# A change to a kernel

A Trainium2 kernel in raw Bass. Each change is traced through the code before it is run; then its result is given, and at the end why.

## The inputs

From the reference program:

~~~python
kernel_name = 'mk_flamingo_gated_d2_seqx_r8_9a86ac'
~~~

The reference program's inputs, by name, type and shape:

~~~text
x: float32 [4, 256, 256]
ctx_512: float32 [4, 256, 64]
g_xattn: float32 [2]
g_ffn: float32 [2]
L0_xattn_W0: float32 [8, 64, 32]
L0_xattn_a_self0: float32 [8, 32]
L0_xattn_a_neigh0: float32 [8, 32]
L0_xattn_b0: float32 [8, 32]
L0_xattn_W1: float32 [8, 256, 32]
L0_xattn_a_self1: float32 [8, 32]
L0_xattn_a_neigh1: float32 [8, 32]
L0_xattn_b1: float32 [8, 32]
L0_ffn_gate_w: float32 [704, 256]
L0_ffn_up_w: float32 [704, 256]
L0_ffn_down_w: float32 [256, 704]
L0_ffn_gate_s: float32 [704]
L0_ffn_up_s: float32 [704]
L0_ffn_down_s: float32 [256]
L1_xattn_Wq: float32 [64, 64]
L1_xattn_Wk: float32 [64, 64]
L1_xattn_gamma_raw: float32 []
L1_ffn_gate_w: float32 [8, 256]
L1_ffn_w1: float32 [8, 512, 256]
L1_ffn_w2: float32 [8, 256, 512]
L1_ffn_w3: float32 [8, 512, 256]
~~~

## The kernel

This version passes the check below. Parts that the changes do not touch are left out, as marked.

~~~python
from contextlib import ExitStack
import concourse.bass as bass
from concourse import mybir
F32, I32, U32 = mybir.dt.float32, mybir.dt.int32, mybir.dt.uint32
ALU = mybir.AluOpType
ACT = mybir.ActivationFunctionType
AX = mybir.AxisListType
P = 128
B, N, C = 4, 256, 256
T = B * N // P
D = 64
H, FO = 8, 32
WX = H * FO + 2 * H
INTER = 704
IT = -(-INTER // P)
E, F = 8, 512
# ... lines 17 to 23 left out
HT = T // 2
HN = HT * P
EPS = 1e-5
BIG = 1e10
LEAD, ULPS, LOGIT = 2e4, 2.0 ** -21, 2000.0
def rows(ap):
# ... lines 30 to 32 left out
    flat = ap if len(ap.shape) == 1 else ap.rearrange("a b -> (a b)")
    return flat.rearrange("(a n) -> a n", a=1).to_broadcast([P, n])
def build(nc, x_in, ctx_in, ctxT_in, g_xattn, g_ffn, gamma, w0_in, w0T_in, b0_in, w1_in, w1T_in, a_in, b1_in,
          gw_in, uw_in, dw_in, gs_in, us_in, ds_in, wq_in, wk_in, rg_in, e1_in, e3_in, e2_in,
          out, force_general=False):
    xn3_dram = nc.dram_tensor("xn3_rows", [B * N, C], F32, kind="Internal").ap()
    ctx = ExitStack()
    with ctx:
        def sb(name, shape, dt=F32):
            return ctx.enter_context(nc.sbuf_tensor(name, shape, dt))
        def sem(name):
            return ctx.enter_context(nc.semaphore(name))
        PS = ctx.enter_context(nc.psum_tensor("PS", [P, 8, 512], F32))
        ident = sb("ident", [P, P])
        ones = sb("ones", [P, P])
        before = sb("before", [P, P])
# ... lines 49 to 55 left out
        ctx_s = sb("ctx_s", [P, T, D])
        ctxT = sb("ctxT", [D, B * N])
        w0x = sb("w0x", [D, WX])
        w1x = sb("w1x", [P, 2, WX])
        b0 = sb("b0", [P, 2])
        b1 = sb("b1", [P, C])
        gates = sb("gates", [P, 5])
        tg = sb("tg", [P, 5])
        cc = sb("cc", [P, 4])
        e1 = sb("e1", [P, E * 1024])
        e3 = sb("e3", [P, E * 1024])
        e2 = sb("e2", [P, E * 1024])
        gw = e1[:, 5 * 1024:5 * 1024 + 2 * INTER].rearrange("p (k n) -> p k n", k=2)
        uw = e3[:, 5 * 1024:5 * 1024 + 2 * INTER].rearrange("p (k n) -> p k n", k=2)
        dw = e2[:, 5 * 1024:5 * 1024 + IT * C].rearrange("p (k n) -> p k n", k=IT)
        gs = sb("gs", [P, IT])
        us = sb("us", [P, IT])
        hgs = sb("hgs", [P, IT])
        cgu = sb("cgu", [P, IT])
        dsr = sb("dsr", [P, C])
        wq = sb("wq", [D, D])
# ... lines 77 to 90 stand in the diff
        xnT = sb("xnT", [P, 2, 2, HN])
        th = sb("th", [P, 2, F])
        wbuf = sb("wbuf", [P, 2, F])
        hT = sb("hT", [P, IT, HN])
# ... lines 95 to 100 stand in the diff
        a2 = sb("a2", [P, T, N])
        top8 = sb("top8", [P, 2, 8])
        rs = sb("rs", [P, 3, HT])
        stat = sb("stat", [P, HT, 6])
        mv = sb("mv", [P, HT, 2])
        veps = sb("veps", [P, HT])
        rstd = sb("rstd", [P, HT])
        top = sb("top", [P, HT, 8])
        good = sb("good", [P, HT + 2 * HT * 2 * H])
        gsm = sb("gsm", [P, 2 * HT * 2 * H])
# ... lines 111 to 124 stand in the diff
        idxf = sb("idxf", [P, T, 2])
        O = sb("O", [P, 2, T, E])
        Os = sb("Os", [P, T, E])
# ... lines 128 to 179 left out
        sim_copied = sem("sim_copied")
# ... lines 181 to 190 left out
        hotT_done = sem("hotT_done")
        hotT_copied = sem("hotT_copied")
        g0_done = sem("g0_done")
        g0_copied = sem("g0_copied")
        h0_done = sem("h0_done")
        h0_exp = sem("h0_exp")
        h0_ready = sem("h0_ready")
        feat_done = sem("feat_done")
        feat_copied = sem("feat_copied")
        out1_done = sem("out1_done")
        out1_read = sem("out1_read")
        out1_exp = sem("out1_exp")
        good_ready = sem("good_ready")
        graph_over = sem("graph_over")
        bad_counted = sem("bad_counted")
        flag_ready = sem("flag_ready")
# ... lines 207 to 242 left out
        y_done = sem("y_done")
        y_scaled = sem("y_scaled")
# ... lines 245 to 261 stand in the diff
        BATCH_STEPS = PRE_STEPS + MID_STEPS + POST_STEPS + 2 * H * HEAD_STEPS
        block = ctx.enter_context(nc.Block())
        @block.sync
        def _(sp):
            xv = x_in.rearrange("(t p) c -> p t c", p=P)
            sp.dma_start(x[:, 0:HT, :], xv[:, 0:HT, :]).then_inc(x_loaded[0], 16)
            sp.dma_start(ctxT[:, :], ctxT_in).then_inc(qk_loaded, 16)
            sp.dma_start(ctx_s[:, :, :], ctx_in.rearrange("(t p) d -> p t d", p=P)).then_inc(ctx_loaded, 16)
            sp.dma_start(w0x[:, 0:H * FO], w0_in).then_inc(gat_loaded, 16)
            sp.dma_start(w1x[:, :, 0:H * FO], w1_in.rearrange("(k p) n -> p k n", p=P)).then_inc(gat_loaded, 16)
            sp.dma_start(b0[:, :], b0_in).then_inc(gat_loaded, 16)
            sp.dma_start(b1[:, :], rows(b1_in)).then_inc(gat_loaded, 16)
# ... lines 274 to 282 left out
            sp.dma_start(dsr[:, :], rows(ds_in)).then_inc(ffn_loaded, 16)
            sp.dma_start(rg[:, :, :], rg_in.rearrange("(k p) n -> p k n", p=P)).then_inc(router_loaded, 16)
# ... lines 285 to 294 stand in the diff
                    load_expert(5)
                    load_expert(6)
                sp.wait_ge(x3_ready, h + 1)
                sp.dma_start(out.rearrange("(t p) c -> p t c", p=P)[:, h * HT:(h + 1) * HT, :],
                             xr[:, h * HT:(h + 1) * HT, :]).then_inc(out_stored, 16)
# ... lines 300 to 305 left out
        def _(pool):
            done = [0]
            def own(ins):
                done[0] += 1
                ins.then_inc(pool_done, 1)
                pool.wait_ge(pool_done, done[0])
            pool.memset(ones[:, :], 1.0).then_inc(consts, 1)
# ... lines 313 to 326 left out
            pool.memset(zc[:, 0:2 * C], 0.0).then_inc(consts, 1)
# ... lines 328 to 331 left out
            def gather(j, q):
                pool.tensor_copy(gidx[q][:, :], idsu[:, bass.ds(j, 1)]).then_inc(gidx_set, 1)
# ... lines 334 to 339 left out
            def scatter(j, q):
                pool.tensor_copy(sidx[q][:, :], idsu[:, bass.ds(j, 1)]).then_inc(sidx_set, 1)
# ... lines 342 to 344 left out
                pool.indirect_dma_start(
                    out=out, out_offset=bass.IndirectOffsetOnAxis(ap=sidx[q][:, 0:1], axis=0),
                    in_=yv[q], in_offset=None,
                    bounds_check=bound, oob_is_err=False, compute_op=ALU.add).then_inc(scattered[q], 16)
# ... lines 349 to 378 left out
        def _(act):
            copy = ACT.Copy
# ... lines 381 to 385 left out
            act.dma_start(avec, a_in.rearrange("l (k p) n -> p l k n", p=P)).then_inc(logits_loaded, 16)
            act.dma_start(w0T, w0T_in.rearrange("(k p) n -> p k n", p=P)).then_inc(logits_loaded, 16)
            act.dma_start(w1T, w1T_in.rearrange("(k p) n -> p k n", p=P)).then_inc(logits_loaded, 16)
            act.wait_ge(gates_loaded, 48)
            act.activation(tg[:, 0:4], gates[:, 0:4], ACT.Tanh)
            act.activation(tg[:, 4:5], gates[:, 4:5], ACT.Tanh, scale=0.5).then_inc(gates_tanh, 1)
            def sims(h):
                for q in range(2):
                    act.wait_ge(qk_done, q + 1)
                    act.activation(qk[0:D, q * 512:(q + 1) * 512].rearrange("p (a n) -> p a n", a=1),
                                   PS[0:D, q:q + 1, :], copy).then_inc(qk_copied, 1)
                for q in range(2):
                    act.wait_ge(qk_done, q + 3)
                    act.activation(zb[0:D, q * 512:(q + 1) * 512], PS[0:D, 2 + q, :], copy).then_inc(qk_copied, 1)
                for q in range(4):
                    act.wait_ge(sim_done, q + 1)
                    act.activation(sim[:, 2 * q:2 * q + 2, :], PS[:, q, :].rearrange("p (a n) -> p a n", a=2),
                                   copy, scale=1.0 / 16.0).then_inc(sim_copied, 1)
# ... lines 404 to 414 stand in the diff
                act.activation(a2[:, :, :], sim[:, :, :], ACT.Tanh, scale=0.5).then_inc(act_done, 1)
                act.wait_ge(act_done, 1)
                act.activation(a2[:, :, :], a2[:, :, :], copy, bias=1.0).then_inc(sig_ready, 1)
# ... lines 418 to 447 stand in the diff
                    start = b * BATCH_STEPS + 1
                    for at in (PRE_STEPS, PRE_STEPS + H * HEAD_STEPS + MID_STEPS):
                        with act.Fori(0, H) as hd:
                            act.wait_ge(sem_g, start + hd * HEAD_STEPS + (at + 6))
                            act.activation(gEa[:, 0, :], gEb[:, 0, :], ACT.Exp, bias=gnm[:, 0:1],
                                           accum_out=gsum[:, 0:1])
                            act.activation(gEa[:, 1, :], gEb[:, 1, :], ACT.Exp, bias=gnm[:, 1:2],
                                           accum_out=gsum[:, 1:2]).then_inc(sem_g, 1)
                        act.wait_ge(sem_g, start + (at + H * HEAD_STEPS + 2))
                        act.activation(gEb[:, :, :], gEa[:, :, :], ACT.Exp).then_inc(sem_g, 1)
                act.wait_ge(sem_g, 1 + 2 * BATCH_STEPS)
            def graph_check(h):
                act.wait_ge(flag_ready, h + 1)
# ... lines 461 to 463 left out
            def transposed(n):
                act.wait_ge(xnT_done, n + 1)
                if n >= 2:
                    act.wait_ge(ffn_u_done, IT * (n - 1))
                act.activation(xnT[:, n % 2, :, :], PS[:, 6:8, :], copy).then_inc(xnT_copied, 1)
            def ffn_norm(h):
                transposed(XT["ffn", h])
            def ffn_up(h, it):
# ... lines 472 to 478 left out
                act.activation(th[0:M, n % 2, :], PS[0:M, n % 2, :], ACT.Tanh,
                               scale=hgs[0:M, it:it + 1]).then_inc(ffn_tanh, 1)
            def router(h):
                transposed(XT["moe", h])
            steps = dict(sims=sims, logits=logits, sigmoids=sigmoids, graph_hot=graph_hot, graph_first=graph_first,
                         graph_hidden=graph_hidden, graph_feat=graph_feat, graph_out=graph_out,
                         graph_check=graph_check, ffn_norm=ffn_norm, ffn_up=ffn_up, router=router)
# ... lines 486 to 492 left out
            def copy_xgT(j, q):
                act.wait_ge(xgT_done, j + 1)
                act.activation(xgT[q], PS[:, 4, q * 256:(q + 1) * 256].rearrange("p (k n) -> p k n", k=2),
                               copy).then_inc(xgT_copied, 1)
# ... lines 497 to 499 left out
            def copy_hhT(j, q):
                act.wait_ge(hhT_done, j + 1)
                act.activation(hhT[q], PS[:, 5, :], copy).then_inc(hhT_copied, 1)
            def scale_y(j, q):
                act.wait_ge(y_done, j + 1)
                act.activation(yv[q], PS[:, 6 + q, 0:C], copy,
                               scale=coef[:, bass.ds(j, 1)]).then_inc(y_scaled, 1)
# ... lines 507 to 529 left out
        def _(dve):
            done = [0]
            def own(ins):
                done[0] += 1
                ins.then_inc(dve_done, 1)
                dve.wait_ge(dve_done, done[0])
# ... lines 536 to 541 left out
            def stats(src, n):
                for i in range(HT):
                    ins = dve.bn_stats(stat[:, i, :], src[:, i, :])
                own(ins)
                for i in range(HT):
                    ins = dve.bn_aggr(mv[:, i, :], stat[:, i, :])
                own(ins)
                dve.tensor_scalar(veps[:, :], mv[:, :, 1], EPS, None, ALU.add).then_inc(var_ready, 1)
                if n:
                    search(1)
                dve.wait_ge(rstd_ready, n + 1)
            def half(t, h):
                return t[:, h * HT:(h + 1) * HT, :]
            def thresholds():
                k = (TOPK - 1) % 8
                for t in range(0, T, 2):
                    removed = [None, None]
                    for r in range(ROUNDS):
# ... lines 560 to 565 left out
                        for q in range(2):
# ... lines 567 to 571 left out
                            else:
                                dve.scalar_tensor_tensor(out=a2[:, t + q, :], in0=sim[:, t + q, :],
                                                         scalar=top8[:, q, k:k + 1], in1=a2[:, t + q, :],
                                                         op0=ALU.is_ge, op1=ALU.mult).then_inc(a2_ready, 1)
# ... lines 576 to 578 left out
            def search(n):
                for _ in range(n):
                    if rounds_done[0] < ROUNDS * T // 2:
                        if rounds_done[0] == 0:
                            dve.wait_ge(sig_ready, 1)
                        if rounds_done[0] and rounds_done[0] % ROUNDS == 0:
                            dve.wait_ge(a2_ready, 2 * (rounds_done[0] // ROUNDS))
                        next(searching)
                        rounds_done[0] += 1
            def graph_hot(h):
                if h == 0:
                    dve.wait_ge(consts, CONSTS)
# ... lines 591 to 608 stand in the diff
                own(dve.tensor_scalar(good[:, 8:12], good[:, 4:8], ULPS, LEAD, ALU.mult, ALU.add))
                own(dve.tensor_tensor(good[:, 4:8], top[:, :, 0], top[:, :, 1], ALU.subtract))
                own(dve.tensor_tensor(good[:, 0:4], good[:, 4:8], good[:, 8:12], ALU.is_gt))
                if h == 0:
                    setup()
            def setup():
                dve.wait_ge(gates_tanh, 1)
                own(dve.tensor_scalar(cc[:, 0:1], tg[:, 4:5], 0.5, 0.5, ALU.mult, ALU.add))
                own(dve.tensor_scalar(cc[:, 1:2], cc[:, 0:1], -1.0, 1.0, ALU.mult, ALU.add))
                own(dve.tensor_tensor(cc[:, 2:3], cc[:, 1:2], tg[:, 1:2], ALU.mult))
                own(dve.tensor_scalar(cc[:, 3:4], cc[:, 0:1], tg[:, 1:2], 0.25, ALU.mult, ALU.mult))
                dve.wait_ge(ffn_loaded, 16 * 7)
                own(dve.tensor_scalar(hgs[:, :], gs[:, :], 0.5, None, ALU.mult))
                own(dve.tensor_tensor(cgu[:, :], hgs[:, :], us[:, :], ALU.mult))
# ... lines 623 to 634 stand in the diff
                dve.wait_ge(st0_copied, 1)
                n = HT * 2 * H
                own(dve.scalar_tensor_tensor(out=gsm[:, 0:n].rearrange("p (t n) -> p t n", t=HT),
# ... lines 638 to 644 stand in the diff
                dve.tensor_scalar(gmin[:, 1:2], gmin[:, 0:1], -1.0, 1.0 if not force_general else 2.0,
# ... lines 646 to 656 stand in the diff
                g = general[h]
                dve.memset(gnm[:, :], 0.0).then_inc(g, 1)
                def step(at, ins):
                    ins.then_inc(g, 1)
                def heads(start, at, b):
                    with dve.Fori(0, H) as hd:
                        k = start + hd * HEAD_STEPS + at
# ... lines 664 to 669 left out
                        for m in range(2):
                            ins = dve.tensor_scalar(gEa[:, m, :], PS[:, 6, 0:N],
                                                    gfeat[:, m, bass.ds(hd + H * FO, 1)], None, ALU.add)
                        ins.then_inc(g, 1)
                        dve.wait_ge(g, k + 3)
                        dve.scalar_tensor_tensor(out=gEb[:, :, :], in0=gEa[:, :, :], scalar=0.2, in1=gEa[:, :, :],
                                                 op0=ALU.mult, op1=ALU.max).then_inc(g, 1)
# ... lines 677 to 683 stand in the diff
                        dve.wait_ge(g, k + 7)
                        dve.reciprocal(grs[:, :], gsum[:, :]).then_inc(g, 1)
                        dve.wait_ge(g, k + 9)
                        dve.tensor_copy(gEb[:, :, :], PS[:, 7, :].rearrange("p (a b) -> p a b", a=2)).then_inc(g, 1)
                        dve.wait_ge(g, k + 11)
                        for m in range(2):
                            ins = dve.tensor_scalar(gout[:, m, bass.ds(hd * FO, FO)],
                                                    PS[:, 6, m * FO:(m + 1) * FO], grs[:, m:m + 1], None, ALU.mult)
                        ins.then_inc(g, 1)
                with dve.Fori(0, 2) as b:
                    start = b * BATCH_STEPS + 1
                    dve.wait_ge(g, start)
                    dve.tensor_copy(gctxT[:, :], ctxT[:, bass.ds(b * N + h * HN, N)]).then_inc(g, 1)
                    dve.wait_ge(g, start + 2)
                    dve.tensor_copy(gfeat[:, :, :], PS[:, 6:8, 0:WX]).then_inc(g, 1)
# ... lines 699 to 706 left out
                    dve.tensor_scalar(gEa[:, :, :], gEb[:, :, :], -1.0, None, ALU.add).then_inc(g, 1)
# ... lines 708 to 714 left out
                    dve.tensor_copy(gfeat[:, :, :], PS[:, 6:8, 0:WX]).then_inc(g, 1)
                    heads(start, PRE_STEPS + H * HEAD_STEPS + MID_STEPS, b)
                    k = start + (PRE_STEPS + 2 * H * HEAD_STEPS + MID_STEPS)
                    dve.wait_ge(g, k)
                    dve.tensor_tensor(gout[:, :, :], gout[:, :, :], b1[:, :].unsqueeze(1).to_broadcast([P, 2, C]),
                                      ALU.add).then_inc(g, 1)
                    dve.wait_ge(g, k + 1)
                    dve.tensor_scalar(gEa[:, :, :], gout[:, :, :], 0.0, None, ALU.min).then_inc(g, 1)
# ... lines 723 to 734 stand in the diff
                    general_path(h)
                add_graph(h)
            def normalise(h, n):
                stats(half(xr, h), n)
                for i in range(HT):
                    ins = dve.tensor_scalar(xn[:, i, :], xr[:, h * HT + i, :], mv[:, i, 0:1], rstd[:, i:i + 1],
                                            ALU.subtract, ALU.mult)
                return ins
            def ffn_norm(h):
                if h == 1:
                    dve.wait_ge(xnT_done, 1)
                normalise(h, LN["ffn", h]).then_inc(xn_ready, 1)
            def ffn_up(h, it):
# ... lines 748 to 750 left out
                own(dve.scalar_tensor_tensor(out=wbuf[0:M, n % 2, :], in0=th[0:M, n % 2, :], scalar=1.0,
                                             in1=PS[0:M, n % 2, :], op0=ALU.add, op1=ALU.mult))
                dve.wait_ge(ffn_u_done, n + 1)
                if h == 1:
                    dve.wait_ge(down_done, 1)
                dve.scalar_tensor_tensor(out=hT[0:M, it, :], in0=wbuf[0:M, n % 2, :], scalar=cgu[0:M, it:it + 1],
                                         in1=PS[0:M, 2 + n % 2, :], op0=ALU.mult, op1=ALU.mult)\
# ... lines 758 to 769 stand in the diff
                stats(half(xr, h), LN["attn", h])
                own(dve.tensor_scalar(rs[:, 0, :], rstd[:, :], cc[:, 2:3], None, ALU.mult))
                own(dve.scalar_tensor_tensor(out=rs[:, 1, :], in0=mv[:, :, 0], scalar=-1.0, in1=rs[:, 0, :],
                                             op0=ALU.mult, op1=ALU.mult))
                own(dve.tensor_scalar(rs[:, 2, :], rs[:, 0, :], 1.0, None, ALU.add))
                for i in range(HT):
                    ins = dve.tensor_scalar(xr[:, h * HT + i, :], xr[:, h * HT + i, :], rs[:, 2, i:i + 1],
# ... lines 777 to 779 left out
                xh = half(xr, h).rearrange("p t c -> p (t c)")
# ... lines 781 to 784 left out
            def router(h):
# ... lines 786 to 790 left out
                normalise(h, LN["moe", h]).then_inc(xn_ready, 1)
                dve.wait_ge(scores_done, h + 1)
                dve.tensor_copy(half(sc, h), PS[:, 6, 0:HT * E].rearrange("p (t e) -> p t e", t=HT))\
                   .then_inc(scores_read, 1)
                dve.wait_ge(scores_read, h + 1)
                for t in range(h * HT, (h + 1) * HT):
                    ins = dve.max(out=mx8[:, t, :], in_=sc[:, t, :])
                own(ins)
                for t in range(h * HT, (h + 1) * HT):
                    ins = dve.max_index(out=ix8[:, t, :], in_max=mx8[:, t, :], in_values=sc[:, t, :])
                own(ins)
            FILL = {}
            steps = dict(graph_hot=graph_hot, graph_hidden=graph_hidden,
                         graph_feat=graph_feat, graph_out=graph_out, graph_check=graph_check,
                         ffn_norm=ffn_norm, ffn_up=ffn_up, ffn_down=ffn_down, attn=attn, router=router)
            for stage in SCHEDULE:
                name, *at = stage
                if name in steps:
                    steps[name](*at)
                search(FILL.get(stage, 0))
# ... lines 811 to 815 left out
            dve.tensor_tensor(Os[:, :, :], O[:, 0], O[:, 1], ALU.add).then_inc(onehots_ready, 1)
# ... lines 817 to 847 left out
            dve.tensor_scalar(eoff[:, :], eblk[:, :], float(E - 1), 1024.0, ALU.min, ALU.mult).then_inc(eoff_ready, 1)
# ... lines 849 to 873 left out
            dve.tensor_tensor(idsu[:, :], PS[:, 6, NL:2 * NL], lst[:, :], ALU.add).then_inc(list_ready, 1)
            def gate(j, me):
                dve.wait_ge(silu_tanh, j + 1)
                dve.scalar_tensor_tensor(out=wbuf[:, me, :], in0=th[:, me, :], scalar=1.0, in1=PS[:, me, :],
                                         op0=ALU.add, op1=ALU.mult).then_inc(w_ready, 1)
                dve.wait_ge(w_ready, j + 1)
                dve.wait_ge(up3_done, j + 1)
                dve.tensor_tensor(hh[me], wbuf[:, me, :], PS[:, 2 + me, :], ALU.mult).then_inc(gated, 1)
# ... lines 882 to 892 left out
        def _(pe):
            def sims(h):
# ... lines 895 to 900 left out
                for t in range(T):
                    b = t // 2
                    mm = pe.matmul(PS[:, t // 2, (t % 2) * N:(t % 2 + 1) * N], qk[0:D, t * P:(t + 1) * P],
                                   zb[0:D, b * N:(b + 1) * N], start=True, stop=True)
                    if t % 2:
# ... lines 906 to 921 stand in the diff
                for b in range(2):
# ... lines 923 to 943 stand in the diff
                for i in range(HT):
# ... lines 945 to 951 stand in the diff
                pe.wait_ge(feat_copied, HT * (h + 1))
# ... lines 953 to 961 stand in the diff
                g = general[h]
                def heads(start, at):
                    with pe.Fori(0, H) as hd:
                        k = start + hd * HEAD_STEPS + at
                        pe.wait_ge(g, k + 1)
                        for m in range(2):
                            mm = pe.matmul(PS[:, 6, m * P:(m + 1) * P], ones[:, :], gD[:, m, :], start=True, stop=True)
# ... lines 969 to 981 left out
                with pe.Fori(0, 2) as b:
# ... lines 983 to 997 left out
                    for m in range(2):
                        for kk in range(2):
                            mm = pe.matmul(PS[:, 6 + m, 0:WX], gout[:, kk, m * P:(m + 1) * P], w1x[:, kk, :],
                                           start=(kk == 0), stop=(kk == 1))
                    mm.then_inc(g, 1)
                    heads(start, PRE_STEPS + H * HEAD_STEPS + MID_STEPS)
# ... lines 1004 to 1010 stand in the diff
                    general_path(h)
            def turn_tokens(n):
                pe.wait_ge(xn_ready, n + 1)
                for i in range(HT):
                    for k in range(2):
                        mm = pe.transpose(PS[:, 6 + k, i * P:(i + 1) * P], xn[:, i, k * P:(k + 1) * P], ident[:, :])
                mm.then_inc(xnT_done, 1)
            def ffn_norm(h):
                turn_tokens(XT["ffn", h])
                pe.wait_ge(xnT_copied, XT["ffn", h] + 1)
                if h == 0:
                    pe.wait_ge(ffn_loaded, 16 * 7)
                    pe.wait_ge(sim_copied, 4)
            def ffn_up(h, it):
# ... lines 1025 to 1033 left out
            def ffn_down(h):
                pe.wait_ge(ffn_h_ready, IT * (h + 1))
# ... lines 1036 to 1044 left out
            def attn(h):
# ... lines 1046 to 1058 left out
            def router(h):
# ... lines 1060 to 1067 left out
            steps = dict(sims=sims, logits=logits, graph_hot=graph_hot, graph_first=graph_first,
                         graph_hidden=graph_hidden, graph_feat=graph_feat, graph_out=graph_out,
                         graph_check=graph_check, ffn_norm=ffn_norm, ffn_up=ffn_up, ffn_down=ffn_down, attn=attn,
                         router=router)
# ... lines 1072 to 1092 left out
            pe.matmul(PS[:, 7, 0:1], ones[:, :], one8[:, 0:1], start=True, stop=True).then_inc(list_done, 1)
# ... lines 1094 to 1123 left out
            at = expert(0)
# ... lines 1125 to 1128 left out
            def pair(i, first=False):
                for q in range(2):
                    j = i * 2 + (1 + q)
                    me, other = (q + 1) % 2, q
                    at = expert(j)
# ... lines 1134 to 1197 left out
~~~

## The check

Each version is built for the chip and then run in the instruction-level simulator with its race detector on. The run must end, and the outputs must be finite and agree with the reference within bounds. A version can fail by a data race, a semaphore race, a deadlock, NaN or inf, wrong values, a read of memory that it has not written, or a refusal by the build. The simulator fills memory that was never written with NaN and refuses most reads of bytes that still belong to an earlier tile.

## Change 1, to the kernel above

~~~diff
--- before.py
+++ after.py
@@ -77,14 +77,14 @@
         wk = sb("wk", [D, D])
         rg = sb("rg", [P, 2, E])
         xr = x
-        mask = e1[:, 7 * 1024:8 * 1024].rearrange("p (t c) -> p t c", t=HT)
-        hot = e3[:, 7 * 1024:8 * 1024].rearrange("p (t c) -> p t c", t=HT)
-        hotT = e2[:, 7 * 1024:8 * 1024].rearrange("p (b m c) -> p b m c", b=2, m=2)
-        g0T = sb("g0T", [D, HN])
-        h0T = sb("h0T", [P, 2, HN])
-        feat = sb("feat", [P, HT, WX])
+        at = (7 * 1024, 3 * 1024)
+        mask = [e1[:, a:a + 1024].rearrange("p (t c) -> p t c", t=HT) for a in at]
+        hot = [e3[:, a:a + 1024].rearrange("p (t c) -> p t c", t=HT) for a in at]
+        hotT = [e2[:, a:a + 1024].rearrange("p (b m c) -> p b m c", b=2, m=2) for a in at]
+        g0T = [sb("g0T", [D, HN]), e3[0:D, 4 * 1024:4 * 1024 + HN]]
+        h0T = [sb("h0T", [P, 2, HN]), e2[:, 4 * 1024:5 * 1024].rearrange("p (k n) -> p k n", k=2)]
+        feat = [sb("feat", [P, HT, WX]), sb("feat1", [P, HT, WX])]
         st0 = sb("st0", [P, T, 2 * H])
-        za = sb("za", [P, HT * C])
         zb = sb("zb", [P, HT * C])
         zc = sb("zc", [P, HT * C])
         xn = sb("xn", [P, HT, C])
@@ -95,6 +95,7 @@
         w0T = wbuf[:, 0, 0:2 * D].rearrange("p (k n) -> p k n", k=2)
         avec = wbuf[:, 0, 2 * D:2 * D + 4 * 2 * H].rearrange("p (l k n) -> p l k n", l=2, k=2)
         w1T = wbuf[:, 1, :].rearrange("p (k n) -> p k n", k=2)
+        z = [zb, zc]
         qk = zc
         sim = sb("sim", [P, T, N])
         work = sb("work", [P, 2, N])
@@ -111,14 +112,14 @@
         gmin = sb("gmin", [P, 2])
         flag = sb("flag", [P, 2], I32)
         gctxT = sb("gctxT", [D, N])
-        gfeat = feat[:, 0:2, :]
+        gfeat = feat[0][:, 0:2, :]
         gD = sb("gD", [P, 2, P])
-        gEa = h0T[:, 0, :].rearrange("p (a n) -> p a n", a=2)
-        gEb = h0T[:, 1, :].rearrange("p (a n) -> p a n", a=2)
+        gEa = h0T[0][:, 0, :].rearrange("p (a n) -> p a n", a=2)
+        gEb = h0T[0][:, 1, :].rearrange("p (a n) -> p a n", a=2)
         gnm = sb("gnm", [P, 2])
         gsum = sb("gsum", [P, 2])
         grs = sb("grs", [P, 2])
-        gout = feat[:, 2:4, 0:C]
+        gout = feat[0][:, 2:4, 0:C]
         sc = sb("sc", [P, T, E])
         mx8 = sb("mx8", [P, T, 8])
         ix8 = sb("ix8", [P, T, 8], U32)
@@ -245,17 +246,17 @@
         sidx_set = sem("sidx_set")
         scattered = [sem(f"scattered{q}") for q in range(2)]
         CONSTS = 11
-        LN = {("graph", 0): 0, ("ffn", 0): 1, ("graph", 1): 2, ("ffn", 1): 3,
+        BANK = (6, 4)
+        LN = {("graph", 0): 0, ("graph", 1): 1, ("ffn", 0): 2, ("ffn", 1): 3,
               ("attn", 0): 4, ("moe", 0): 5, ("attn", 1): 6, ("moe", 1): 7}
         XT = {("ffn", 0): 0, ("ffn", 1): 1, ("moe", 0): 2, ("moe", 1): 3}
-        SCHEDULE = ([("sims", 0), ("logits", 0), ("graph_hot", 0), ("graph_first", 0), ("graph_hidden", 0),
-                     ("graph_feat", 0), ("sigmoids", 0),
-                     ("graph_out", 0), ("graph_check", 0), ("ffn_norm", 0)]
-                    + [s for it, g in enumerate(["graph_hot", "graph_first", "graph_hidden", "graph_feat",
-                                                 "graph_out", "graph_check"])
-                       for s in [("ffn_up", 0, it), (g, 1)]]
-                    + [("ffn_down", 0), ("ffn_norm", 1), ("ffn_up", 1, 0), ("ffn_up", 1, 1),
-                       ("attn", 0), ("ffn_up", 1, 2), ("ffn_up", 1, 3), ("router", 0),
+        SCHEDULE = ([("sims", 0), ("graph_hot", 0), ("graph_first", 0), ("logits", 0), ("graph_hot", 1),
+                     ("graph_hidden", 0), ("graph_first", 1), ("graph_feat", 0), ("graph_hidden", 1),
+                     ("graph_out", 0), ("graph_feat", 1), ("sigmoids", 0), ("graph_check", 0), ("graph_out", 1),
+                     ("ffn_norm", 0), ("graph_check", 1)]
+                    + [("ffn_up", 0, it) for it in range(2)] + [("ffn_norm", 1)]
+                    + [("ffn_up", 0, it) for it in range(2, IT)] + [("ffn_down", 0), ("ffn_up", 1, 0),
+                       ("ffn_up", 1, 1), ("ffn_up", 1, 2), ("attn", 0), ("ffn_up", 1, 3), ("router", 0),
                        ("ffn_up", 1, 4), ("ffn_up", 1, 5), ("ffn_down", 1), ("attn", 1), ("router", 1)])
         HEAD_STEPS = 12
         PRE_STEPS, MID_STEPS, POST_STEPS = 3, 7, 5
@@ -285,10 +286,11 @@
             def load_expert(e):
                 for w, src in ((e1, e1_in), (e3, e3_in), (e2, e2_in)):
                     sp.dma_start(w[:, e * 1024:(e + 1) * 1024], src[e]).then_inc(experts_loaded, 16)
-            for e in range(5):
+            for e in range(3):
                 load_expert(e)
             sp.wait_ge(graph_over, 2)
-            load_expert(7)
+            for e in (3, 4, 7):
+                load_expert(e)
             for h in range(2):
                 if h == 1:
                     sp.wait_ge(down_done, 2)
@@ -404,11 +406,11 @@
             def logits(h):
                 act.wait_ge(gat_loaded, 16 * 4)
                 act.wait_ge(wa_done, 1)
-                act.activation(w0x[:, H * FO:WX], PS[0:D, 5, 0:2 * H], copy)
-                act.activation(w1x[:, :, H * FO:WX], PS[:, 5, 2 * H:6 * H].rearrange("p (k n) -> p k n", k=2),
+                act.activation(w0x[:, H * FO:WX], PS[0:D, 0, 0:2 * H], copy)
+                act.activation(w1x[:, :, H * FO:WX], PS[:, 0, 2 * H:6 * H].rearrange("p (k n) -> p k n", k=2),
                                copy).then_inc(wa_copied, 1)
                 act.wait_ge(st0_done, 1)
-                act.activation(st0[:, :, :], PS[:, 4, 0:T * 2 * H].rearrange("p (t n) -> p t n", t=T),
+                act.activation(st0[:, :, :], PS[:, 1, 0:T * 2 * H].rearrange("p (t n) -> p t n", t=T),
                                copy).then_inc(st0_copied, 1)
             def sigmoids(h):
                 act.wait_ge(sim_copied, 4)
@@ -418,30 +420,23 @@
             def graph_hot(h):
                 for b in range(2):
                     act.wait_ge(hotT_done, 2 * h + b + 1)
-                    if h == 1:
-                        act.wait_ge(out1_done, 1)
-                    act.activation(hotT[:, b, :, :], PS[:, 6 + b, :].rearrange("p (m n) -> p m n", m=2),
+                    act.activation(hotT[h][:, b, :, :], PS[:, BANK[h] + b, :].rearrange("p (m n) -> p m n", m=2),
                                    copy).then_inc(hotT_copied, 1)
             def graph_first(h):
                 act.wait_ge(g0_done, h + 1)
-                if h == 1:
-                    act.wait_ge(h0_done, 1)
-                act.activation(g0T[:, :], PS[0:D, 6, :], copy).then_inc(g0_copied, 1)
+                act.activation(g0T[h][:, :], PS[0:D, BANK[h], :], copy).then_inc(g0_copied, 1)
             def graph_hidden(h):
                 act.wait_ge(h0_done, h + 1)
                 for k in range(2):
-                    ins = act.activation(zb[:, k * HN:(k + 1) * HN], PS[:, 6 + k, :], ACT.Exp, bias=b0[:, k:k + 1])
+                    ins = act.activation(z[h][:, k * HN:(k + 1) * HN], PS[:, BANK[h] + k, :], ACT.Exp, bias=b0[:, k:k + 1])
                 ins.then_inc(h0_exp, 1)
             def graph_feat(h):
                 for i in range(HT):
                     act.wait_ge(feat_done, HT * h + i + 1)
-                    if h == 1:
-                        act.wait_ge(out1_done, 1)
-                        act.wait_ge(good_ready, 1)
-                    act.activation(feat[:, i, :], PS[:, 6 + i % 2, 0:WX], copy).then_inc(feat_copied, 1)
+                    act.activation(feat[h][:, i, :], PS[:, BANK[h] + i % 2, 0:WX], copy).then_inc(feat_copied, 1)
             def graph_out(h):
                 act.wait_ge(out1_done, h + 1)
-                act.activation(zb[:, :], PS[:, 6:8, :].rearrange("p b n -> p (b n)"), ACT.Exp).then_inc(out1_exp, 1)
+                act.activation(z[h][:, :], PS[:, BANK[h]:BANK[h] + 2, :].rearrange("p b n -> p (b n)"), ACT.Exp).then_inc(out1_exp, 1)
             def general_path(h):
                 sem_g = general[h]
                 with act.Fori(0, 2) as b:
@@ -591,18 +586,16 @@
                 dve.wait_ge(x_loaded[h], 16)
                 stats(half(x, h), LN["graph", h])
                 for i in range(HT):
-                    ins = dve.tensor_scalar(za[:, i * C:(i + 1) * C], x[:, h * HT + i, :], mv[:, i, 0:1],
+                    ins = dve.tensor_scalar(mask[h][:, i, :], x[:, h * HT + i, :], mv[:, i, 0:1],
                                             rstd[:, i:i + 1], ALU.subtract, ALU.mult)
                 own(ins)
-                own(dve.tensor_scalar(mask[:, :, :].rearrange("p a b -> p (a b)"), za[:, :], 1.0, BIG,
-                                      ALU.subtract, ALU.mult))
-                for i in range(HT):
-                    ins = dve.max(out=top[:, i, :], in_=mask[:, i, :])
+                flat = mask[h].rearrange("p a b -> p (a b)")
+                own(dve.tensor_scalar(flat, flat, 1.0, BIG, ALU.subtract, ALU.mult))
+                for i in range(HT):
+                    ins = dve.max(out=top[:, i, :], in_=mask[h][:, i, :])
                 own(ins)
-                if h == 1:
-                    dve.wait_ge(hotT_done, 2)
-                for i in range(HT):
-                    ins = dve.tensor_scalar(hot[:, i, :], mask[:, i, :], top[:, i, 0:1], None, ALU.is_ge)
+                for i in range(HT):
+                    ins = dve.tensor_scalar(hot[h][:, i, :], mask[h][:, i, :], top[:, i, 0:1], None, ALU.is_ge)
                     ins.then_inc(hot_ready, 1)
                 own(dve.scalar_tensor_tensor(out=good[:, 4:8], in0=top[:, :, 0], scalar=-1.0,
                                              in1=top[:, :, 0], op0=ALU.mult, op1=ALU.max))
@@ -623,12 +616,10 @@
                 dve.tensor_scalar(dsr[:, :], dsr[:, :], tg[:, 2:3], None, ALU.mult).then_inc(scales_ready, 1)
             def graph_hidden(h):
                 dve.wait_ge(h0_exp, h + 1)
-                own(dve.tensor_scalar(za[:, :], zb[:, :], 1.0, 1.0, ALU.min, ALU.subtract))
-                if h == 1:
-                    dve.wait_ge(feat_done, HT)
+                own(dve.tensor_scalar(z[h][:, :], z[h][:, :], 1.0, 1.0, ALU.min, ALU.subtract))
                 for k in range(2):
-                    ins = dve.scalar_tensor_tensor(out=h0T[:, k, :], in0=PS[:, 6 + k, :], scalar=b0[:, k:k + 1],
-                                                   in1=za[:, k * HN:(k + 1) * HN], op0=ALU.add, op1=ALU.max)
+                    ins = dve.scalar_tensor_tensor(out=h0T[h][:, k, :], in0=PS[:, BANK[h] + k, :],
+                                                   scalar=b0[:, k:k + 1], in1=z[h][:, k * HN:(k + 1) * HN], op0=ALU.add, op1=ALU.max)
                 ins.then_inc(h0_ready, 1)
             def graph_feat(h):
                 dve.wait_ge(feat_copied, HT * (h + 1))
@@ -638,7 +629,7 @@
                                              in0=half(st0, h), scalar=-1.0, in1=half(st0, h),
                                              op0=ALU.mult, op1=ALU.max))
                 own(dve.scalar_tensor_tensor(out=gsm[:, n:2 * n].rearrange("p (t n) -> p t n", t=HT),
-                                             in0=feat[:, :, H * FO:WX], scalar=-1.0, in1=feat[:, :, H * FO:WX],
+                                             in0=feat[h][:, :, H * FO:WX], scalar=-1.0, in1=feat[h][:, :, H * FO:WX],
                                              op0=ALU.mult, op1=ALU.max))
                 own(dve.tensor_scalar(good[:, HT:HT + 2 * n], gsm[:, :], LOGIT, None, ALU.is_le))
                 own(dve.tensor_reduce(gmin[:, 0:1], good[:, :], AX.X, ALU.min))
@@ -646,11 +637,12 @@
                                   ALU.mult, ALU.add).then_inc(good_ready, 1)
             def graph_out(h):
                 dve.wait_ge(out1_exp, h + 1)
-                own(dve.tensor_scalar(za[:, :], zb[:, :], 1.0, 1.0, ALU.min, ALU.subtract))
-                own(dve.tensor_tensor(za[:, :], PS[:, 6:8, :].rearrange("p b n -> p (b n)"), za[:, :], ALU.max))
+                own(dve.tensor_scalar(z[h][:, :], z[h][:, :], 1.0, 1.0, ALU.min, ALU.subtract))
+                own(dve.tensor_tensor(z[h][:, :], PS[:, BANK[h]:BANK[h] + 2, :].rearrange("p b n -> p (b n)"),
+                                      z[h][:, :], ALU.max))
             def add_graph(h):
                 xh = half(xr, h).rearrange("p t c -> p (t c)")
-                dve.scalar_tensor_tensor(out=xh, in0=za[:, :], scalar=tg[:, 0:1], in1=xh,
+                dve.scalar_tensor_tensor(out=xh, in0=z[h][:, :], scalar=tg[:, 0:1], in1=xh,
                                          op0=ALU.mult, op1=ALU.add).then_inc(graph_over, 1)
                 dve.wait_ge(graph_over, h + 1)
             def general_path(h):
@@ -677,7 +669,7 @@
                         dve.wait_ge(g, k + 4)
                         dve.tensor_tensor(gEb[:, :, :].rearrange("p a b -> p (a b)"),
                                           gEb[:, :, :].rearrange("p a b -> p (a b)"),
-                                          mask[:, :, :].rearrange("p a b -> p (a b)")[:, bass.ds(b * (2 * N), 2 * N)],
+                                          mask[h].rearrange("p a b -> p (a b)")[:, bass.ds(b * (2 * N), 2 * N)],
                                           ALU.add).then_inc(g, 1)
                         dve.wait_ge(g, k + 5)
                         dve.tensor_reduce(gnm[:, :], gEb[:, :, :], AX.X, ALU.max, negate=True).then_inc(g, 1)
@@ -723,12 +715,12 @@
                     dve.wait_ge(g, k + 3)
                     dve.tensor_scalar(gEa[:, :, :], gEb[:, :, :], -1.0, None, ALU.add).then_inc(g, 1)
                     dve.wait_ge(g, k + 4)
-                    dve.tensor_tensor(za[:, bass.ds(b * (2 * C), 2 * C)].rearrange("p (a c) -> p a c", a=2),
+                    dve.tensor_tensor(z[h][:, bass.ds(b * (2 * C), 2 * C)].rearrange("p (a c) -> p a c", a=2),
                                       gEa[:, :, :], gout[:, :, :], ALU.max).then_inc(g, 1)
                 dve.wait_ge(g, 1 + 2 * BATCH_STEPS)
             def graph_check(h):
                 dve.wait_ge(bad_counted, h + 1)
-                dve.tensor_scalar(flag[:, h:h + 1], PS[:, 5, 0:1], 1.0, None, ALU.min).then_inc(flag_ready, 1)
+                dve.tensor_scalar(flag[:, h:h + 1], PS[:, 3, 0:1], 1.0, None, ALU.min).then_inc(flag_ready, 1)
                 dve.wait_ge(flag_ready, h + 1)
                 r = dve.value_load(flag[0:1, h:h + 1], min_val=0, max_val=1)
                 with dve.If(r):
@@ -758,12 +750,12 @@
                    .then_inc(ffn_h_ready, 1)
             def ffn_down(h):
                 dve.wait_ge(down_done, h + 1)
-                dve.tensor_tensor(za[:, :].rearrange("p (t c) -> p t c", t=HT),
+                dve.tensor_tensor(z[h][:, :].rearrange("p (t c) -> p t c", t=HT),
                                   PS[:, 4:6, :].rearrange("p b (t c) -> p (b t) c", t=2),
                                   dsr[:, :].unsqueeze(1).to_broadcast([P, HT, C]), ALU.mult).then_inc(down_read, 1)
                 dve.wait_ge(down_read, h + 1)
                 own(dve.tensor_tensor(half(xr, h).rearrange("p t c -> p (t c)"),
-                                      half(xr, h).rearrange("p t c -> p (t c)"), za[:, :], ALU.add))
+                                      half(xr, h).rearrange("p t c -> p (t c)"), z[h][:, :], ALU.add))
             def attn(h):
                 while rounds_done[0] < ROUNDS * HT // 2 * (h + 1):
                     search(1)
@@ -906,16 +898,17 @@
                         mm.then_inc(sim_done, 1)
             def logits(h):
                 pe.wait_ge(logits_loaded, 48)
+                pe.wait_ge(sim_copied, 2)
                 for k in range(2):
-                    pe.matmul(PS[0:D, 5, 0:2 * H], w0T[:, k, :], avec[:, 0, k, :], start=(k == 0), stop=(k == 1))
+                    pe.matmul(PS[0:D, 0, 0:2 * H], w0T[:, k, :], avec[:, 0, k, :], start=(k == 0), stop=(k == 1))
                 for f in range(2):
                     for k in range(2):
-                        mm = pe.matmul(PS[:, 5, (f + 1) * 2 * H:(f + 2) * 2 * H], w1T[:, k, f * P:(f + 1) * P],
+                        mm = pe.matmul(PS[:, 0, (f + 1) * 2 * H:(f + 2) * 2 * H], w1T[:, k, f * P:(f + 1) * P],
                                        avec[:, 1, k, :], start=(k == 0), stop=(k == 1))
                 mm.then_inc(wa_done, 1)
                 pe.wait_ge(wa_copied, 1)
                 for t in range(T):
-                    mm = pe.matmul(PS[:, 4, t * 2 * H:(t + 1) * 2 * H], ctxT[:, t * P:(t + 1) * P],
+                    mm = pe.matmul(PS[:, 1, t * 2 * H:(t + 1) * 2 * H], ctxT[:, t * P:(t + 1) * P],
                                    w0x[:, H * FO:WX], start=True, stop=True)
                 mm.then_inc(st0_done, 1)
             def graph_hot(h):
@@ -923,21 +916,21 @@
                     pe.wait_ge(hot_ready, HT * h + 2 * b + 2)
                     for m in range(2):
                         for n in range(2):
-                            mm = pe.transpose(PS[:, 6 + b, m * 256 + n * P:m * 256 + (n + 1) * P],
-                                              hot[:, 2 * b + n, m * P:(m + 1) * P], ident[:, :])
+                            mm = pe.transpose(PS[:, BANK[h] + b, m * 256 + n * P:m * 256 + (n + 1) * P],
+                                              hot[h][:, 2 * b + n, m * P:(m + 1) * P], ident[:, :])
                     mm.then_inc(hotT_done, 1)
             def graph_first(h):
                 pe.wait_ge(ctx_loaded, 16)
                 pe.wait_ge(hotT_copied, 2 * h + 2)
                 for b in range(2):
                     for m in range(2):
-                        mm = pe.matmul(PS[0:D, 6, b * 256:(b + 1) * 256], ctx_s[:, h * HT + 2 * b + m, :],
-                                       hotT[:, b, m, :], start=(m == 0), stop=(m == 1))
+                        mm = pe.matmul(PS[0:D, BANK[h], b * 256:(b + 1) * 256], ctx_s[:, h * HT + 2 * b + m, :],
+                                       hotT[h][:, b, m, :], start=(m == 0), stop=(m == 1))
                 mm.then_inc(g0_done, 1)
             def graph_hidden(h):
                 pe.wait_ge(g0_copied, h + 1)
                 for k in range(2):
-                    mm = pe.matmul(PS[:, 6 + k, :], w0x[:, k * P:(k + 1) * P], g0T[:, :], start=True, stop=True)
+                    mm = pe.matmul(PS[:, BANK[h] + k, :], w0x[:, k * P:(k + 1) * P], g0T[h][:, :], start=True, stop=True)
                 mm.then_inc(h0_done, 1)
             def graph_feat(h):
                 pe.wait_ge(h0_ready, h + 1)
@@ -945,7 +938,7 @@
                     if i >= 2:
                         pe.wait_ge(feat_copied, HT * h + i - 1)
                     for k in range(2):
-                        mm = pe.matmul(PS[:, 6 + i % 2, 0:WX], h0T[:, k, i * P:(i + 1) * P], w1x[:, k, :],
+                        mm = pe.matmul(PS[:, BANK[h] + i % 2, 0:WX], h0T[h][:, k, i * P:(i + 1) * P], w1x[:, k, :],
                                        start=(k == 0), stop=(k == 1))
                     mm.then_inc(feat_done, 1)
             def graph_out(h):
@@ -953,9 +946,10 @@
                 for i in range(HT):
                     b, n = i // 2, i % 2
                     for m in range(2):
-                        mm = pe.matmul(PS[:, 6 + b, n * 256:(n + 1) * 256], hotT[:, b, m, n * P:(n + 1) * P],
-                                       feat[:, 2 * b + m, 0:H * FO], start=(m == 0), stop=False)
-                    mm = pe.matmul(PS[:, 6 + b, n * 256:(n + 1) * 256], ones[0:1, :], b1[0:1, :],
+                        mm = pe.matmul(PS[:, BANK[h] + b, n * 256:(n + 1) * 256],
+                                       hotT[h][:, b, m, n * P:(n + 1) * P],
+                                       feat[h][:, 2 * b + m, 0:H * FO], start=(m == 0), stop=False)
+                    mm = pe.matmul(PS[:, BANK[h] + b, n * 256:(n + 1) * 256], ones[0:1, :], b1[0:1, :],
                                    start=False, stop=True)
                 mm.then_inc(out1_done, 1)
             def general_path(h):
@@ -1004,7 +998,7 @@
                 pe.wait_ge(g, 1 + 2 * BATCH_STEPS)
             def graph_check(h):
                 pe.wait_ge(good_ready, h + 1)
-                pe.matmul(PS[:, 5, 0:1], ones[:, :], gmin[:, 1:2], start=True, stop=True).then_inc(bad_counted, 1)
+                pe.matmul(PS[:, 3, 0:1], ones[:, :], gmin[:, 1:2], start=True, stop=True).then_inc(bad_counted, 1)
                 pe.wait_ge(flag_ready, h + 1)
                 r = pe.value_load(flag[0:1, h:h + 1], min_val=0, max_val=1)
                 with pe.If(r):
~~~

### Trace

**Step 1. The hunks in order.**
- 77: `mask`, `hot` and `hotT` become pairs at columns 7168 and 3072 of `e1`/`e3`/`e2`. `g0T[1]` is `e3[0:D, 4096:4608]`, `h0T[1]` is `e2[4096:5120]`, `feat1` is new and `za` is gone.
- 95: `z = [zb, zc]`; `qk` stays `zc`.
- 111: the general path's aliases use `feat[0]` and `h0T[0]`.
- 245: `BANK = (6, 4)`, new `LN` numbers, new `SCHEDULE`.
- 285: experts 3 and 4 load after `graph_over` 2.
- 404: logits are read from banks 0 and 1.
- 418: ACT's graph steps use `[h]` buffers, and their waits for h == 1 go.
- 591 to 723: DVE does the same; the count of bad rows is read from bank 3.
- 758: `ffn_down` uses `z[h]`.
- 906 to 1004: PE waits `sim_copied` 2 before logits, and uses `BANK[h]` and bank 3.

**Step 2. Space and overlays.** `za` was 4·256·4 = 4096 bytes and `feat1` is 4·272·4 = 4352, so growth is 256 bytes. The total cannot be formed from the printed lines. Columns 3072 to 5120 belong to experts 3 and 4, which load only behind `sp.wait_ge(graph_over, 2)`. The weights `gw`, `uw` and `dw` begin at column 5120 and end by 6656, so they touch neither slot. `graph_over` 2 comes from `add_graph(1)`, after `out1_done` 2 and the check. That covers PE's reads of `hotT[1]`, `h0T[1]` and `g0T[1]`, and DVE's of `mask[1]`.

**Step 3. `zb` and `zc` as results.** Are the sims operands still being read when ACT writes `z[h]`? ACT writes `z[0]` after `act.wait_ge(h0_done, 1)`, whose matmul follows the sims matmuls on PE. The Trainium skill's page on TensorE says matmuls start and complete in program order, so those reads are over. The same holds for `z[1]` and `h0_done` 2. The pool's `memset(zc[:, 0:2 * C])` counts into `consts`; DVE waits `CONSTS` before the first hot matrix, hence before any `h0_done`. What later uses `zc` on the pool side is left out.

**Step 4. PSUM.** Logits write bank 0, then bank 1. `pe.wait_ge(sim_copied, 2)` covers ACT's reads of exactly these two. The `st0` read of bank 1 precedes `ffn_up(0, 1)`: DVE waits `st0_copied` before `good_ready` 1, and PE waits that in `graph_check(0)`. Bank 3 for the check: `good_ready` 1 needs `feat_copied` 4, which ACT issues after all four sim copies on its strict FIFO. The second check matmul follows PE's wait on `flag_ready` 1. Banks 4 and 5 belong to h = 1 until `graph_out(1)`, well before `ffn_down(0)`. No conflict appears here.

**Step 5. Shared statistics.** `top`, `good`, `gsm` and `gmin` were not paired. DVE now runs `graph_hot(1)` before `graph_feat(0)`, so `good[:, 0:4]` holds half 1's lead flags when `graph_feat(0)` reduces `good`. Does this change the output? Only when a row of half 0 has a top gap below about 2.8e4 out of values scaled by 1e10 and half 1 has none. That is unlikely with drawn data, but the guard for half 0 is weakened.

**Step 6. LN order.** DVE calls `stats` with n = 0 in `graph_hot(0)`, 1 in `graph_hot(1)`, 2 and 3 in the two `ffn_norm`, then 4, 5, 6, 7. The order matches `rstd_ready` n + 1. However, `stats` has another member that depends on n:

`if n: search(1)`

The old n = 1 was `("ffn", 0)`, after `sigmoids` in the schedule. The new n = 1 is `("graph", 1)`, fifth in the schedule, while `("sigmoids", 0)` is twelfth.

**Step 7. What `search(1)` does on that trip.** No printed DVE step before `graph_hot(1)` calls `search`: n = 0 skips it, and `FILL = {}` gives `search(0)`. So `rounds_done[0]` is 0, provided its left-out initial value is 0. With `ROUNDS * T // 2` positive, DVE meets

`if rounds_done[0] == 0: dve.wait_ge(sig_ready, 1)`

This wait stands before `dve.wait_ge(rstd_ready, n + 1)`, and so before the mask, the maximum and the `hot_ready` increments of half 1.

**Step 8. Can ACT raise `sig_ready` without DVE?** The printed increment is in `sigmoids`, on the second activation of `a2`. ACT's program under the schedule is sims, `graph_hot(0)`, `graph_first(0)`, logits, `graph_hot(1)`, `graph_hidden(0)`, `graph_first(1)`, `graph_feat(0)`, `graph_hidden(1)`, `graph_out(0)`, `graph_feat(1)`, then sigmoids.
- `graph_hot(0)`: `hotT_done` 1 and 2 come from `hot_ready` 2 and 4, which DVE gave in half 0. It passes.
- `graph_first(0)` and logits: `g0_done` 1, `wa_done` and `st0_done` come from PE alone. They pass.
- `graph_hot(1)`, b = 0: `act.wait_ge(hotT_done, 3)`. PE raises it only after `pe.wait_ge(hot_ready, HT * 1 + 0 + 2)`, that is 6.

`hot_ready` stands at 4. Increments 5 to 8 come from DVE's half 1 loop, which lies behind the wait on `sig_ready`.

**Step 9. Testing for an escape.** Could ACT get past in another order? One engine runs its instruction stream in order, and a wait blocks what follows, so `sigmoids` cannot overtake. Is the gate met by a leftover count? `sig_ready` starts empty and its printed producer is that one activation. Could PE go ahead? PE is in its own `graph_hot(1)` at `hot_ready` 6. The cycle closes: DVE waits for ACT, ACT waits for PE, PE waits for DVE. Inputs do not enter into it.

**Step 10. Remaining places.** `setup()` at the end of `graph_hot(0)` waits for `gates_tanh` and `ffn_loaded`, which ACT and DMAs raise independently. `general_path(1)` uses banks 6 and 7 after `ffn_norm(0)`, where PE has waited `xnT_copied` 1. `ffn_norm(1)` has `dve.wait_ge(xnT_done, 1)` before it rewrites `xn`.

**Step 11. Weighing.** The stale lead flags in step 5 would matter only on rare data. The cycle of steps 6 to 9 is met on every schedule, early in the run, before any output is stored. The forecast is a hang with DVE at `sig_ready`, ACT at `hotT_done` 3 and PE at `hot_ready` 6. What stays uncertain is only the left-out starting value of `rounds_done` and the size of `ROUNDS`.

Verdict before the run: it deadlocks (chance of passing: 3 in 100).

### Result

The version deadlocked.

~~~text
DeadlockException: Deadlock detected!
simulate(): machine quiescent with 59 timeline(s) still parked — deadlock:
  core 0 I-129: parked on SemWait { wait: SyncWait { sync_type: semaphore, id: 116, ant_name: Some("var_ready"), wait_mode: sem_ge_imm, wait_value: Some(3), wait_reg: None }, receive_overhead_ns: 35 }
  core 0 I-2008: parked on SemWait { wait: SyncWait { sync_type: semaphore, id: 131, ant_name: Some("hot_ready"), wait_mode: sem_ge_imm, wait_value: Some(6), wait_reg: None }, receive_overhead_ns: 29 }
[cut]
~~~

## Trying a fix

Steps 6 to 9 found it; PE's `hot_ready` 6 is theirs, and `var_ready` 3 likely waits downstream. Starting `search` at n = 2 suffices. Likewise, `graph_hot(1)` overwrites half 0's flags, and `graph_feat(1)` can overwrite `gmin` before `graph_check(0)` reads it: hence late flags and per-half columns.

~~~diff
--- before.py
+++ after.py
@@ -543,5 +543,5 @@
                 own(ins)
                 dve.tensor_scalar(veps[:, :], mv[:, :, 1], EPS, None, ALU.add).then_inc(var_ready, 1)
-                if n:
+                if n > 1:
                     search(1)
                 dve.wait_ge(rstd_ready, n + 1)
@@ -598,4 +598,8 @@
                     ins = dve.tensor_scalar(hot[h][:, i, :], mask[h][:, i, :], top[:, i, 0:1], None, ALU.is_ge)
                     ins.then_inc(hot_ready, 1)
+                if h == 0:
+                    lead()
+                    setup()
+            def lead():
                 own(dve.scalar_tensor_tensor(out=good[:, 4:8], in0=top[:, :, 0], scalar=-1.0,
                                              in1=top[:, :, 0], op0=ALU.mult, op1=ALU.max))
@@ -603,6 +607,4 @@
                 own(dve.tensor_tensor(good[:, 4:8], top[:, :, 0], top[:, :, 1], ALU.subtract))
                 own(dve.tensor_tensor(good[:, 0:4], good[:, 4:8], good[:, 8:12], ALU.is_gt))
-                if h == 0:
-                    setup()
             def setup():
                 dve.wait_ge(gates_tanh, 1)
@@ -625,4 +627,6 @@
                 dve.wait_ge(feat_copied, HT * (h + 1))
                 dve.wait_ge(st0_copied, 1)
+                if h == 1:
+                    lead()
                 n = HT * 2 * H
                 own(dve.scalar_tensor_tensor(out=gsm[:, 0:n].rearrange("p (t n) -> p t n", t=HT),
@@ -633,6 +637,6 @@
                                              op0=ALU.mult, op1=ALU.max))
                 own(dve.tensor_scalar(good[:, HT:HT + 2 * n], gsm[:, :], LOGIT, None, ALU.is_le))
-                own(dve.tensor_reduce(gmin[:, 0:1], good[:, :], AX.X, ALU.min))
-                dve.tensor_scalar(gmin[:, 1:2], gmin[:, 0:1], -1.0, 1.0 if not force_general else 2.0,
+                own(dve.tensor_reduce(gmin[:, h:h + 1], good[:, :], AX.X, ALU.min))
+                dve.tensor_scalar(gmin[:, h:h + 1], gmin[:, h:h + 1], -1.0, 1.0 if not force_general else 2.0,
                                   ALU.mult, ALU.add).then_inc(good_ready, 1)
             def graph_out(h):
@@ -999,5 +1003,5 @@
             def graph_check(h):
                 pe.wait_ge(good_ready, h + 1)
-                pe.matmul(PS[:, 3, 0:1], ones[:, :], gmin[:, 1:2], start=True, stop=True).then_inc(bad_counted, 1)
+                pe.matmul(PS[:, 3, 0:1], ones[:, :], gmin[:, h:h + 1], start=True, stop=True).then_inc(bad_counted, 1)
                 pe.wait_ge(flag_ready, h + 1)
                 r = pe.value_load(flag[0:1, h:h + 1], min_val=0, max_val=1)
~~~

DVE reaches half 1's `hot_ready` increments without `sig_ready`; the first search then falls in `ffn_norm(0)`, after `sigmoids`. `attn` still completes the rounds it needs. Column h of `gmin` separates the check from the next result, and deferring half 1's flags keeps half 0's. No space is added. The left-out waits on PE and the pool remain the main risk, since the deadlock hid everything behind `graph_hot(1)`. Chance of passing: 77 in 100.

The patched version passed the check.

The pass confirms that the deadlock is gone and that no second fault showed; the patched version was not run on a chip. The patch cures the fault and gives up only the search inside `stats` at n = 1, which `attn` makes up. The hunks for `gmin` and for half 0's flags follow from the code, but no run tested them alone. That `var_ready` 3 waits downstream was a guess at left-out lines.

## Why change 1 failed

The code decides the case: an engine's in-order stream cannot pass an unmet wait, so a wait is safe only if its producer does not depend on what stands behind it. Before the change, n = 1 was `("ffn", 0)`, scheduled after `sigmoids`, so the wait on `sig_ready` in `search(1)` was met. A chip would hang too; the Trainium skill's page on debugging hangs names unsatisfiable semaphore waits as a cause (not run).

The trace in hindsight. Steps 6 to 9 decided it and hold. Step 7 rested on the left-out start of `rounds_done` and on `ROUNDS`; the deadlock, and its end once the search at n = 1 was gone, make both assumptions likely. The printed part of the message shows PE at `hot_ready` 6 but not DVE at `sig_ready`. That end of the cycle rests on the code and on the patch, in which only the hunk `if n > 1:` changes which waits DVE meets before half 1's `hot_ready` increments.

Step 5's overwritten lead flags are a second fault of the failing version. The patched version computes half 1's flags in `graph_feat(1)`, after half 0's are reduced. Step 5 named `gmin` as unpaired but did not follow it: `graph_feat(1)` on DVE rewrites `gmin[:, 1:2]` with no printed order against PE's read in `graph_check(0)`, likely a race, masked by the hang. The patched version splits it by `h`. Neither fault was shown by a run.

To carry over. When a schedule is reordered and its step numbers are reassigned, check every branch keyed on those numbers, such as `if n: search(1)`, for a wait whose producer now comes later in another engine's order. Check also that every scratch tensor shared by the two interleaved halves is read before the other half rewrites it.
